# A change to a kernel

A Trainium2 kernel in raw Bass. Each change is traced through the code before it is run; then its result is given, and at the end why.

## The inputs

The reference program's inputs, by name, type and shape:

~~~text
x: float32 [8, 256, 128]
ctx_1024: float32 [8, 64, 128]
mask_SxS2_bk0: bool [256, 64]
L0_attn_Uq: float32 [8, 16, 32]
L0_attn_Vq: float32 [8, 32, 16]
L0_attn_bq: float32 [8, 16]
L0_attn_Uk: float32 [8, 16, 32]
L0_attn_Vk: float32 [8, 32, 16]
L0_attn_bk: float32 [8, 16]
L0_attn_Uv: float32 [8, 16, 32]
L0_attn_Vv: float32 [8, 32, 16]
L0_attn_bv: float32 [8, 16]
L0_xattn_Wq: float32 [128, 128]
L0_xattn_bq: float32 [128]
L0_xattn_Wk: float32 [128, 128]
L0_xattn_bk: float32 [128]
L0_xattn_Wv: float32 [128, 128]
L0_xattn_bv: float32 [128]
L0_xattn_Wo: float32 [128, 128]
L0_xattn_bo: float32 [128]
L0_ffn_router_w: float32 [8, 128]
L0_ffn_experts_bias: float32 [8]
L0_ffn_w1: float32 [8, 128, 256]
L0_ffn_w3: float32 [8, 128, 256]
L0_ffn_w2: float32 [8, 256, 128]
L0_ffn_sw1: float32 [1, 128, 256]
L0_ffn_sw3: float32 [1, 128, 256]
L0_ffn_sw2: float32 [1, 256, 128]
~~~

## The kernel

This version passes the check below. Parts that the changes do not touch are left out, as marked.

~~~python
from contextlib import ExitStack
import concourse.bass as bass
from concourse import mybir
from concourse.alu_op_type import AluOpType as ALU
F32 = mybir.dt.float32
BF16 = mybir.dt.bfloat16
U32 = mybir.dt.uint32
U8 = mybir.dt.uint8
ACT = mybir.ActivationFunctionType
AX_X = mybir.AxisListType.X
P = 128
B, S, D = 8, 256, 128
QT = S // P
NT = B * QT
H1, DH1, R1 = 8, 16, 32
H2, DH2, SK = 16, 8, 64
PAIRS = H2 // 2
E, HF = 8, 256
CH = HF // P
GT = 512
NG = B * S // GT
NE = E + 1
EPS = 1e-5
SCALE1 = 1.0 / DH1 ** 0.5
SCALE2 = 1.0 / DH2 ** 0.5
MASKED = -(2.0 ** 100)
TERMS = [3, 2, 1]
NTERM = sum(TERMS)
# ... lines 29 to 31 left out
C2 = SK
K2 = SK + NTERM * DH2
K2M = K2 + 2
SPLIT_STEPS = 3
LN_STEPS = 9
LN_STATS = 7
STAGES = 5
FIRST_FULL, LAST_FULL = STAGES, B - 1
N_STEPS = B + STAGES - 1
def pipeline(eng, step):
    def at(s):
        return [s - k if 0 <= s - k < B else None for k in range(STAGES)]
    for s in range(FIRST_FULL):
        step(at(s))
    with eng.Fori(FIRST_FULL, LAST_FULL + 1) as s:
        step([s - k for k in range(STAGES)])
    for s in range(LAST_FULL + 1, N_STEPS):
        step(at(s))
def on(b):
    return b is not None
def wait_alone(eng, sem, value, carrier):
    eng.wait_ge(sem, value)
    if not isinstance(value, int):
        eng.sem_inc(carrier, 1)
def decoder_kernel(nc, t):
    ctx = ExitStack()
    with ctx:
        def sb(name, shape, dt=F32):
            return ctx.enter_context(nc.sbuf_tensor(name, shape, dt))
        def pb(name, shape, dt=F32):
            return ctx.enter_context(nc.psum_tensor(name, shape, dt))
        def sem(name):
            return ctx.enter_context(nc.semaphore(name))
        ident = sb("ident", [P, P])
        identb = sb("identb", [P, P], BF16)
        headmask = sb("headmask", [P, 2, H1])
# ... lines 68 to 70 left out
        bqk = sb("bqk", [P, 2])
# ... lines 72 to 74 left out
        bx = sb("bx", [P, 3])
        ctxT = sb("ctxT", [P, B * SK])
        maskT = sb("maskT", [SK, S], U8)
# ... lines 78 to 80 left out
        xT = sb("xT", [P, S])
        xres = sb("xres", [P, NT, P])
        x1 = sb("x1", [P, QT, P])
        x2 = sb("x2", [P, QT, P])
        x2T = sb("x2T", [P, B * S])
        qk32 = sb("qk32", [P, 2 * S])
        qkparts = sb("qkparts", [P, 2, 3, S], BF16)
        qkrest = sb("qkrest", [P, 2 * S])
        q2_32 = sb("q2_32", [P, S])
# ... lines 90 to 98 left out
        v2cur = sb("v2cur", [P, PAIRS, 32])
        probs1 = sb("probs1", [P, H1, 2 * S])
        probs2 = sb("probs2", [P, 4, 2 * S])
        k2_32, k2rest = probs1[:, 0, :], probs1[:, 1, :]
        k2parts = probs1.bitcast(BF16)[:, 2:4, :].rearrange("p a q -> p (a q)")[:, 0:3 * B * SK]\
            .rearrange("p (a t) -> p a t", a=3)
        bdV, bdU = (probs2[:].rearrange("p a q -> p (a q)")[:, i * 6 * P:(i + 1) * 6 * P]
                    .rearrange("p (i c d) -> p i c d", i=3, c=2) for i in range(2))
        mx1 = sb("mx1", [P, QT, H1])
# ... lines 108 to 127 left out
        rs1 = sb("rs1", [P, QT])
        rs2 = sb("rs2", [P, QT])
        x1Ts = sb("x1Ts", [P, S])
        w1 = sb("w1", [P, NE, HF])
        w3 = sb("w3", [P, NE, HF])
        w2 = sb("w2", [P, NE, CH, P])
        rwT = sb("rwT", [P, E])
        ebB = sb("ebB", [P, E])
        iotaE = sb("iotaE", [P, E])
        logits = sb("logits", [P, NT, E])
        top = sb("top", [P, NT, 8])
        topi = sb("topi", [P, NT, 8], U32)
# ... lines 140 to 145 left out
        hid, silu = probs1[:, 0:2 * CH, :], probs1[:, 2 * CH:2 * CH + 2, :]
        acc = xres
        yout = probs2[:].rearrange("p a (m d) -> p (a m) d", d=P)
        st3 = sb("st3", [P, NT, 6])
        mv3 = sb("mv3", [P, NT, 2])
        ve3 = sb("ve3", [P, NT])
        rs3 = sb("rs3", [P, NT])
        nh3 = sb("nh3", [P, NT])
        ps_max = [pb(f"ps_max{i}", [P, 512]) for i in range(2)]
        ps_exp = [pb(f"ps_exp{i}", [P, 512]) for i in range(3)]
        ps_pv = pb("ps_pv", [P, 512])
        ps_in = pb("ps_in", [P, 512])
        ps_post = pb("ps_post", [P, 512])
        dram_qk = nc.dram_tensor("qk_parts", [B, 2, 3, P, S], BF16).ap()
        dram_q2 = nc.dram_tensor("q2_parts", [B, 3, P, S], BF16).ap()
        dram_k2 = nc.dram_tensor("k2_parts", [3, P, B * SK], BF16).ap()
        names = """loaded_low loaded_wx loaded_x loaded_xv loaded_res loaded_ffn
            consts_set ones_set bd_built w_ready w_kept k2_ready k2_kept k2_split k2_out k2_stacked v2_ready v2_kept
            mask_set rows_set rows_loaded res_set
            qk_ready qk_kept qk_split qk_out qk_stacked v_ready v_kept
# ... lines 166 to 175 left out
            def __init__(self, eng, name, base=0):
                self.eng, self.sem, self.base, self.k = eng, s[name], base, 0
            def inc(self, ins):
                ins.then_inc(self.sem, 1)
                self.k += 1
            def wait(self):
                wait_alone(self.eng, self.sem, self.base + self.k, s["carrier"])
            def then(self, ins):
                self.inc(ins)
                self.wait()
        def tiles_of(buf, b):
            return buf[:, bass.ds(b * QT, QT), :]
        def tokens_of(buf, b, n=S):
            return buf[:, bass.ds(b * n, n)]
        @block.sync
        def _(sp):
            def load(dst, src, name):
                sp.dma_start(dst, src).then_inc(s[name], 16)
            load(ident[:], t["ident"], "loaded_low")
            load(headmask[:], t["headmask"], "loaded_low")
            load(lowV[:], t["lowV"], "loaded_low")
            load(lowU[:], t["lowU"], "loaded_low")
            load(bqk[:], t["bqk"], "loaded_low")
            load(maskT[:], t["maskT"], "loaded_low")
            load(wx[:], t["wx"], "loaded_wx")
            load(bx[:], t["bx"], "loaded_wx")
            load(ctxT[:], t["ctxT"], "loaded_wx")
# ... lines 203 to 214 left out
            def stack_k(rows, parts, dh, name):
                at = 0
                for n in TERMS:
                    load(rows(at * dh, n * dh), parts[0:n].rearrange("a (d h) t -> (a d) (h t)", d=dh), name)
                    at += n
            def rows_of(buf, first=0):
                return lambda at, n: buf[first + at:first + at + n].rearrange("p h t -> p (h t)")
            load(xT[:], t["xT"][:, 0:S], "loaded_x")
            def step(b):
                b0, b1, b2, b3, b4 = b
                if on(b3):
                    wait_alone(sp, s["q2_out"], 16 * (b3 + 1), s["carrier"])
                    if on(b4):
                        wait_alone(sp, s["xsc_ready"], 4 * (b4 + 1), s["carrier"])
                    stack_q(rows_of(q2S, C2), dram_q2[b3], DH2, "q2_stacked")
                if on(b0):
                    wait_alone(sp, s["qk_ready"], b0 + 1, s["carrier"])
                    load(xT[:], t["xT"][:, bass.ds((b0 + 1) % B * S, S)], "loaded_x")
                if on(b0):
                    wait_alone(sp, s["qk_split"], SPLIT_STEPS * (b0 + 1), s["carrier"])
                    load(dram_qk[b0].rearrange("j a p t -> p (j a) t"),
                         qkparts[:].rearrange("p j a t -> p (j a) t"), "qk_out")
                if on(b1):
                    wait_alone(sp, s["mT_kept"], b1 + 1, s["carrier"])
                    load(qS[M1:M1 + 2, b1 % 2, :, :].rearrange("p h t -> p (h t)"), mrow1[:], "m_stacked")
                if on(b0):
                    wait_alone(sp, s["qk_out"], 16 * (b0 + 1), s["carrier"])
                    if not isinstance(b0, int) or b0 >= 2:
                        wait_alone(sp, s["sc_ready"], H1 * (b0 - 1), s["carrier"])
                    stack_q(rows_of(qS[:, b0 % 2]), dram_qk[b0, 0], DH1, "qk_stacked")
                    stack_k(rows_of(kS[:, b0 % 2]), dram_qk[b0, 1], DH1, "qk_stacked")
                if on(b0):
                    if on(b1):
                        wait_alone(sp, s["v_ready"], b1 + 1, s["carrier"])
                    load(xTv[:], t["xT"][:, bass.ds(b0 * S, S)], "loaded_xv")
                if on(b3):
                    wait_alone(sp, s["m2T_kept"], b3 + 1, s["carrier"])
                    load(q2S[K2:K2 + 2, :, :].rearrange("p h t -> p (h t)"), mrow2[:], "m2_stacked")
                if on(b2):
                    wait_alone(sp, s["q2_split"], SPLIT_STEPS * (b2 + 1), s["carrier"])
                    load(dram_q2[b2].rearrange("a p t -> p a t"), q2parts[:], "q2_out")
                if isinstance(b0, int) and b0 == 1:
                    sp.wait_ge(s["k2_split"], SPLIT_STEPS)
                    load(dram_k2.rearrange("a p t -> p a t"), k2parts, "k2_out")
                    sp.wait_ge(s["k2_out"], 16)
                    stack_k(rows_of(k2S, C2), dram_k2, DH2, "k2_stacked")
            pipeline(sp, step)
            outv = t["out"].rearrange("(n p) d -> p n d", p=P)
            for n in range(NT // 4):
                sp.wait_ge(s["ln3"], 4 + NT + 4 * (n + 1))
                load(outv[:, 4 * n:4 * n + 4, :], yout[:, 4 * n:4 * n + 4, :], "stored")
            sp.wait_ge(s["stored"], 16 * (NT // 4))
        @block.gpsimd
        def _(pool):
            g = nc.gpsimd
# ... lines 270 to 273 left out
            g.memset(neghalf[:], -0.5).then_inc(s["rows_set"], 1)
            g.memset(nh3[:], -0.5).then_inc(s["rows_set"], 1)
            g.memset(cw[:, :, E:NE], 1.0).then_inc(s["rows_set"], 1)
            def load_expert_weights(i):
                dst, routed, shared = ((w1, "w1", "sw1"), (w3, "w3", "sw3"), (w2, "w2", "sw2"))[i]
                pool.dma_start(dst[:, 0:E], t[routed]).then_inc(s["loaded_ffn"], 16)
                pool.dma_start(dst[:, E:NE], t[shared]).then_inc(s["loaded_ffn"], 16)
            def load_router():
                pool.dma_start(rwT[:], t["rwT"]).then_inc(s["loaded_ffn"], 16)
                pool.dma_start(ebB[:], t["ebias"].partition_broadcast(P)).then_inc(s["loaded_ffn"], 16)
                pool.dma_start(iotaE[:], t["iotaE"]).then_inc(s["loaded_ffn"], 16)
            def split(st, src, hi, mid, lo, rest):
                st.inc(g.tensor_tensor(mid, src, hi, ALU.subtract))
                st.then(g.tensor_tensor(rest, src, hi, ALU.subtract))
                st.then(g.tensor_tensor(lo, rest, mid, ALU.subtract))
            def split_k2():
                pool.wait_ge(s["k2_kept"], 2)
                split(Steps(pool, "k2_split"), k2_32, *(k2parts[:, a, :] for a in range(3)), k2rest)
            def add_value_bias():
                pool.wait_ge(s["loaded_res"], 48)
                g.tensor_tensor(xres[:], xres[:], bvB[:].unsqueeze(1).to_broadcast([P, NT, P]),
                                ALU.add).then_inc(s["res_set"], 1)
            def rstd(ln, name, b, mv, ve, rs):
                wait_alone(pool, s[ln], LN_STEPS * b + LN_STATS, s["carrier"])
                st = Steps(pool, name, 2 * b)
                st.then(g.tensor_scalar(ve[:], mv[:, :, 1], EPS, None, ALU.add))
                st.inc(g.tensor_tensor(rs[:], ve[:], neghalf[:], ALU.pow))
            def step(b):
                b0, b1, b2, b3, b4 = b
                if on(b0):
                    wait_alone(pool, s["qk_kept"], b0 + 1, s["carrier"])
                    wait_alone(pool, s["qk_out"], 16 * b0, s["carrier"])
                    split(Steps(pool, "qk_split", SPLIT_STEPS * b0), qk32[:].rearrange("p (j t) -> p j t", j=2),
                          *(qkparts[:, :, a, :] for a in range(3)), qkrest[:].rearrange("p (j t) -> p j t", j=2))
                    if isinstance(b0, int) and b0 == 0:
                        split_k2()
                        add_value_bias()
                    if isinstance(b0, int) and b0 in (1, 2, 3):
                        load_expert_weights(b0 - 1)
                        if b0 == 3:
                            load_router()
                if on(b2):
                    rstd("ln1", "rstd1", b2, mv1, ve1, rs1)
                if on(b4):
                    rstd("ln2", "rstd2", b4, mv2, ve2, rs2)
                if on(b2):
                    wait_alone(pool, s["ln1"], LN_STEPS * (b2 + 1), s["carrier"])
                    g.tensor_tensor(tiles_of(xres, b2), x1[:],
                                    boB[:].unsqueeze(1).to_broadcast([P, QT, P]), ALU.add).then_inc(s["res1"], 1)
                    wait_alone(pool, s["q2_kept"], 2 * (b2 + 1), s["carrier"])
                    wait_alone(pool, s["q2_out"], 16 * b2, s["carrier"])
                    split(Steps(pool, "q2_split", SPLIT_STEPS * b2), q2_32[:], *(q2parts[:, a, :] for a in range(3)),
                          q2rest[:])
                if on(b4):
                    wait_alone(pool, s["ln2"], LN_STEPS * (b4 + 1), s["carrier"])
                    g.tensor_copy(tiles_of(acc, b4), x2[:]).then_inc(s["acc_set"], 1)
            pipeline(pool, step)
            pool.wait_ge(s["ln3"], 4 + NT)
            st = Steps(pool, "rstd3")
            st.then(g.tensor_scalar(ve3[:], mv3[:, :, 1], EPS, None, ALU.add))
            st.inc(g.tensor_tensor(rs3[:], ve3[:], nh3[:], ALU.pow))
        @block.tensor
        def _(pe):
            mm = nc.tensor.matmul
# ... lines 338 to 353 left out
            def max_tile(b, i):
                if i >= 2:
                    pe.wait_ge(s["max_done"], H1 * b + i - 1)
                qt, hp = divmod(i, H1 // 2)
                for j in range(2):
                    h = 2 * hp + j
                    m = mm(ps_max[i % 2][:, j * S:(j + 1) * S], qS[0:K1, b % 2, h, qt * P:(qt + 1) * P],
                           kS[0:K1, b % 2, h, :], start=True, stop=True)
                m.then_inc(s["max_ready"], 1)
# ... lines 363 to 408 left out
            def transpose_heads(b, src, name):
                for qt in range(QT):
                    for g in range(2):
                        c = (qt * 2 + g) * P
                        m = tr(ps_post[:, c:c + P], src[:, g, qt * P:(qt + 1) * P], ident[:])
                m.then_inc(s[name], 1)
            def transpose_tiles(src, name):
                for qt in range(QT):
                    m = tr(ps_post[:, qt * P:(qt + 1) * P], src(qt), ident[:])
                m.then_inc(s[name], 1)
            def transpose_max(mneg, n, name):
                for qt in range(QT):
                    m = tr(ps_max[0].bitcast(BF16)[0:n, qt * P:(qt + 1) * P], mneg[:, qt, :], identb[:])
                m.then_inc(s[name], 1)
            def step(b):
# ... lines 424 to 450 left out
                if on(b2):
                    pe.wait_ge(s["o1_kept"], b2 + 1)
                    if not isinstance(b2, int) or b2 >= 1:
                        pe.wait_ge(s["q2_kept"], 2 * b2)
                    if on(b4):
                        pe.wait_ge(s["x2T_kept"], b4)
                    transpose_heads(b2, o1s, "o1T_ready")
                if on(b4):
                    xscore_tile(b4, 2)
# ... lines 460 to 468 left out
                    max_tile(b1, 6)
                if on(b4):
                    xpv_group(b4, 1)
                if on(b1):
                    max_tile(b1, 7)
                    if on(b0):
                        pe.wait_ge(s["qk_kept"], b0 + 1)
# ... lines 476 to 480 left out
                if on(b4):
                    pe.wait_ge(s["o2_kept"], b4 + 1)
                    if on(b2):
                        pe.wait_ge(s["ln1"], LN_STEPS * b2 + 2)
                    else:
                        pe.wait_ge(s["x2T_kept"], b4)
                    transpose_heads(b4, o2s, "o2T_ready")
                if on(b1):
                    pe.wait_ge(s["m_split"], 2 * (b1 + 1))
                    transpose_max(mneg1, 2 * H1, "mT_ready")
                if on(b3):
# ... lines 492 to 498 left out
                    pe.wait_ge(s["ln2"], LN_STEPS * b4 + 2)
                    transpose_tiles(lambda qt: att2[:, qt * H2:(qt + 1) * H2, :].rearrange("p h d -> p (h d)"),
                                    "att2T_ready")
                if on(b3):
                    if on(b1):
                        pe.wait_ge(s["mT_kept"], b1 + 1)
                    xmax_tile(b3, 1)
# ... lines 506 to 552 left out
                    pe.wait_ge(s["ln2"], LN_STEPS * (b4 + 1))
                    transpose_tiles(lambda qt: x2[:, qt, :], "x2T_ready")
            pipeline(pe, step)
            pe.wait_ge(s["x2T_kept"], B)
            pe.wait_ge(s["loaded_ffn"], 16 * 9)
            for n in range(NT):
                m = mm(ps_in[:, n * E:(n + 1) * E], x2T[:, n * P:(n + 1) * P], rwT[:], start=True, stop=True)
            m.then_inc(s["lg_ready"], 1)
            up = [(ps_exp[0], ps_exp[1]), (ps_exp[2], ps_pv)]
            down = [ps_max[0], ps_max[1]]
            def up_unit(g, u):
                gate, lin = up[u % 2]
                if not (isinstance(g, int) and u < 2):
                    pe.wait_ge(s["hid_done"], g * NE * CH + u - 1)
                e, c = divmod(u, CH)
                x = x2T[:, bass.ds(g * GT, GT)]
                mm(gate[:], w1[:, e, c * P:(c + 1) * P], x, start=True, stop=True)
                mm(lin[:], w3[:, e, c * P:(c + 1) * P], x, start=True, stop=True).then_inc(s["up_ready"], 1)
            def down_unit(g, e):
                n = g * NE + e
                pe.wait_ge(s["hid_done"], (n + 1) * CH)
                if not (isinstance(g, int) and e < 2):
                    pe.wait_ge(s["acc_done"], n - 1)
                for q in range(GT // P):
                    for c in range(CH):
                        m = mm(down[e % 2][:, q * P:(q + 1) * P], hid[:, (e % 2) * CH + c, q * P:(q + 1) * P],
                               w2[:, e, c, :], start=c == 0, stop=c == CH - 1)
                m.then_inc(s["down_ready"], 1)
            def group(g):
                for e in range(NE):
                    for c in range(CH):
                        up_unit(g, e * CH + c)
                    if e >= 1:
                        down_unit(g, e - 1)
                down_unit(g, NE - 1)
            group(0)
            with pe.Fori(1, NG) as g:
                group(g)
        @block.scalar
        def _(act):
            a = nc.scalar.activation
            def copy(out, in_, name, bias=None):
                if bias is None:
                    a(out, in_, ACT.Copy).then_inc(s[name], 1)
                else:
                    a(out, in_, ACT.Identity, bias=bias).then_inc(s[name], 1)
            act.wait_ge(s["w_ready"], 1)
            copy(wqkv[:].rearrange("p i d -> p (i d)"), ps_in[:, 0:3 * P], "w_kept")
            def exp1(b, h):
                act.wait_ge(s["sc_ready"], H1 * b + h + 1)
                a(probs1[:, h, :], ps_exp[(4 + h) % 3][:], ACT.Exp, scale=SCALE1).then_inc(s["exp_done"], 1)
            def step(b):
                b0, b1, b2, b3, b4 = b
                if on(b0):
                    act.wait_ge(s["qk_ready"], b0 + 1)
                    act.wait_ge(s["qk_split"], SPLIT_STEPS * b0)
                    act.wait_ge(s["qk_out"], 16 * b0)
                    for j in range(2):
                        a(qk32[:, j * S:(j + 1) * S], ps_in[:, j * S:(j + 1) * S], ACT.Identity, bias=bqk[:, j:j + 1])
                        m = a(qkparts[:, j, 0, :], ps_in[:, j * S:(j + 1) * S], ACT.Identity, bias=bqk[:, j:j + 1])
                    m.then_inc(s["qk_kept"], 1)
                    if isinstance(b0, int) and b0 == 0:
                        act.wait_ge(s["k2_ready"], 1)
                        copy(k2_32, ps_post[:], "k2_kept", bx[:, 1:2])
                        copy(k2parts[:, 0, :], ps_post[:], "k2_kept", bx[:, 1:2])
                if on(b2):
                    act.wait_ge(s["pv1_done"], 2 * (b2 + 1))
                    copy(o1s[:].rearrange("p g q -> p (g q)"), ps_pv[:], "o1_kept")
                if on(b4):
                    for i in range(4):
                        act.wait_ge(s["xsc_ready"], 4 * b4 + i + 1)
                        a(probs2[:, i, :], ps_exp[i % 3][:], ACT.Exp, scale=SCALE2).then_inc(s["xexp_done"], 1)
                if on(b4):
                    act.wait_ge(s["pv2_done"], 2 * (b4 + 1))
                    copy(o2s[:].rearrange("p g q -> p (g q)"), ps_pv[:], "o2_kept")
                if on(b1):
                    act.wait_ge(s["mT_ready"], b1 + 1)
                    act.wait_ge(s["m_stacked"], 16 * b1)
                    copy(mrow1[:], ps_max[0].bitcast(BF16)[0:2 * H1, 0:S], "mT_kept")
                if on(b4):
                    act.wait_ge(s["att2T_ready"], b4 + 1)
                    copy(att2T[:], ps_post[:, 0:S], "att2T_kept", bx[:, 2:3])
                if on(b1):
                    if isinstance(b1, int) and b1 == 0:
                        act.wait_ge(s["k2_out"], 16)
                    for h in range(4):
                        exp1(b1, h)
                if on(b2):
                    act.wait_ge(s["x1T_ready"], b2 + 1)
                    copy(x1Ts[:], ps_post[:, 0:S], "x1T_kept")
                if on(b1):
                    exp1(b1, 4)
                    exp1(b1, 5)
                if on(b2):
                    act.wait_ge(s["q2_ready"], b2 + 1)
                    act.wait_ge(s["q2_split"], SPLIT_STEPS * b2)
                    act.wait_ge(s["q2_out"], 16 * b2)
                    copy(q2_32[:], ps_post[:, S:2 * S], "q2_kept", bx[:, 0:1])
                    copy(q2parts[:, 0, :], ps_post[:, S:2 * S], "q2_kept", bx[:, 0:1])
                if on(b3):
                    act.wait_ge(s["m2T_ready"], b3 + 1)
                    act.wait_ge(s["m2_stacked"], 16 * b3)
                    copy(mrow2[:], ps_max[0].bitcast(BF16)[0:2 * H2, 0:S], "m2T_kept")
                if on(b1):
                    exp1(b1, 6)
                    exp1(b1, 7)
                if on(b4):
                    act.wait_ge(s["x2T_ready"], b4 + 1)
                    copy(tokens_of(x2T, b4), ps_post[:, 0:S], "x2T_kept")
            pipeline(act, step)
            act.wait_ge(s["route"], 2 * NT + 2)
            a(rw[:, :, 1], gap[:], ACT.Exp).then_inc(s["gap_exp"], 1)
            gates = [ps_exp[0], ps_exp[2]]
            def silus(g):
                for u in range(NE * CH):
                    act.wait_ge(s["up_ready"], g * NE * CH + u + 1)
                    if not (isinstance(g, int) and u < 2):
                        act.wait_ge(s["hid_done"], g * NE * CH + u - 1)
                    a(silu[:, u % 2, :], gates[u % 2][:], ACT.Silu).then_inc(s["silu_done"], 1)
# ... lines 672 to 674 left out
        @block.vector
        def _(dve):
            v = nc.vector
            dve.wait_ge(s["loaded_low"], 96)
            for i in range(3):
                for c in range(2):
                    mask = headmask[:, c, :].unsqueeze(2).to_broadcast([P, H1, DH1])
                    for dst, src in ((bdV, lowV), (bdU, lowU)):
                        order = "p (d h) -> p h d" if dst is bdU and i < 2 else "p (h d) -> p h d"
                        v.tensor_tensor(dst[:, i, c, :].rearrange(order, h=H1),
                                        src[:, i, c, :].unsqueeze(1).to_broadcast([P, H1, DH1]), mask,
                                        ALU.mult).then_inc(s["bd_built"], 1)
            v.tensor_copy(identb[:], ident[:]).then_inc(s["consts_set"], 1)
            v.tensor_scalar(maskneg[:], maskT[:], 0.0, MASKED, ALU.is_equal, ALU.mult).then_inc(s["consts_set"], 1)
            dve.wait_ge(s["consts_set"], 2)
            v.tensor_copy(q2S[0:SK, :, :], maskneg[:].unsqueeze(1).to_broadcast([SK, H2, S]))\
# ... lines 691 to 702 left out
            def max_tile(b, i):
                dve.wait_ge(s["max_ready"], H1 * b + i + 1)
                qt, hp = divmod(i, H1 // 2)
                v.tensor_reduce(mx1[:, qt, 2 * hp:2 * hp + 2], ps_max[i % 2][:].rearrange("p (h k) -> p h k", h=2),
                                AX_X, ALU.max).then_inc(s["max_done"], 1)
# ... lines 708 to 729 left out
            def apply_norm(st, x, b, y, mv, rs):
                for qt in range(QT):
                    st.inc(v.tensor_scalar(x[:, qt, :], y[:, qt, :], mv[:, qt, 0:1], rs[:, qt:qt + 1],
                                           ALU.subtract, ALU.mult))
            def step(b):
# ... lines 735 to 783 left out
                if on(b4):
                    dve.wait_ge(s["rstd2"], 2 * (b4 + 1))
                    apply_norm(ln2, x2, b4, y2, mv2, rs2)
                if on(b3):
                    if on(b4):
                        dve.wait_ge(s["pv2_done"], 2 * (b4 + 1))
                    else:
                        dve.wait_ge(s["v2_kept"], 4)
                        dve.wait_ge(s["ones_set"], 2)
                    v.tensor_copy(k2cur[:], k2S[:, :, bass.ds(b3 * SK, SK)]).then_inc(s["k2cur_set"], 1)
                    v.tensor_copy(v2cur[:], v2aug[:, b3, :, :]).then_inc(s["v2cur_set"], 1)
            pipeline(dve, step)
            dve.wait_ge(s["lg_ready"], 1)
            r = Steps(dve, "route")
            r.then(v.tensor_tensor(logits[:], ps_in[:, 0:NT * E].rearrange("p (n e) -> p n e", e=E),
                                   ebB[:].unsqueeze(1).to_broadcast([P, NT, E]), ALU.add))
            for n in range(NT):
                r.inc(v.max(top[:, n, :], logits[:, n, :]))
            r.wait()
            for n in range(NT):
                r.inc(v.max_index(topi[:, n, :], top[:, n, :], logits[:, n, :]))
            r.inc(v.tensor_tensor(gap[:], top[:, :, 1], top[:, :, 0], ALU.subtract))
            r.wait()
            r.inc(v.tensor_copy(topf[:], topi[:, :, 0:2]))
# ... lines 808 to 818 left out
            def accumulate(g, e):
                dve.wait_ge(s["down_ready"], g * NE + e + 1)
                if not (isinstance(g, int) and e == 0):
                    dve.wait_ge(s["acc_done"], g * NE + e)
                for q in range(GT // P):
                    n = g * (GT // P) + q
                    m = v.scalar_tensor_tensor(acc[:, n, :], down[e % 2][:, q * P:(q + 1) * P], cw[:, n, e:e + 1],
                                               acc[:, n, :], ALU.mult, ALU.add)
                m.then_inc(s["acc_done"], 1)
            def products(g):
                for e in range(NE):
                    if not (isinstance(g, int) and e < 2):
                        dve.wait_ge(s["down_ready"], g * NE + e - 1)
                    for c in range(CH):
                        dve.wait_ge(s["silu_done"], (g * NE + e) * CH + c + 1)
                        v.tensor_tensor(hid[:, (e % 2) * CH + c, :], silu[:, c, :], lins[c][:], ALU.mult)\
                            .then_inc(s["hid_done"], 1)
                    if e >= 1:
                        accumulate(g, e - 1)
                accumulate(g, NE - 1)
            dve.wait_ge(s["acc_set"], B)
            products(0)
            with dve.Fori(1, NG) as g:
                products(g)
            dve.wait_ge(s["acc_done"], NE * NG)
            ln3 = Steps(dve, "ln3")
            for n in range(NT):
                m = v.bn_stats(st3[:, n, :], acc[:, n, :])
                if n % 4 == 3:
                    ln3.inc(m)
            ln3.wait()
            for n in range(NT):
                ln3.inc(v.bn_aggr(mv3[:, n, :], st3[:, n, :]))
            dve.wait_ge(s["rstd3"], 2)
            for n in range(NT):
                ln3.inc(v.tensor_scalar(yout[:, n, :], acc[:, n, :], mv3[:, n, 0:1], rs3[:, n:n + 1],
                                        ALU.subtract, ALU.mult))
def kernel(**inputs):
    import numpy as np
    import concourse.bacc as bacc
# ... lines 859 to 862 left out
    def rows(w):
        return w.reshape(2, P, DH1).transpose(1, 0, 2)
# ... lines 865 to 877 left out
    a["maskT"] = c(i["mask_SxS2_bk0"].T)
    a["rwT"] = c(i["L0_ffn_router_w"].T)
    a["ebias"] = c(i["L0_ffn_experts_bias"])
    for n, src in (("w1", "w1"), ("w3", "w3"), ("sw1", "sw1"), ("sw3", "sw3")):
        a[n] = c(i["L0_ffn_" + src].transpose(1, 0, 2))
    for n in ("w2", "sw2"):
        w = i["L0_ffn_" + n]
        a[n] = c(w.reshape(w.shape[0], CH, P, D).transpose(2, 0, 1, 3))
# ... lines 886 to 892 left out
    a["iotaE"] = np.tile(np.arange(E, dtype=f), (P, 1))
    nc = bacc.Bacc("TRN2", target_bir_lowering=False, num_devices=1)
    t = {n: nc.dram_tensor("in_" + n, v.shape, mybir.dt.from_np(v.dtype), kind="ExternalInput").ap()
         for n, v in a.items()}
    t["out"] = nc.dram_tensor("out", [B * S, D], F32, kind="ExternalOutput").ap()
# ... lines 898 to 901 left out
~~~

## The check

Each version is built for the chip and then run in the instruction-level simulator with its race detector on. The run must end, and the outputs must be finite and agree with the reference within bounds. A version can fail by a data race, a semaphore race, a deadlock, NaN or inf, wrong values, a read of memory that it has not written, or a refusal by the build. The simulator fills memory that was never written with NaN and refuses most reads of bytes that still belong to an earlier tile.

## Change 1, to the kernel above

~~~diff
--- before.py
+++ after.py
@@ -3,6 +3,7 @@
 from concourse import mybir
 from concourse.alu_op_type import AluOpType as ALU
 F32 = mybir.dt.float32
+F32R = mybir.dt.float32r
 BF16 = mybir.dt.bfloat16
 U32 = mybir.dt.uint32
 U8 = mybir.dt.uint8
@@ -19,6 +20,7 @@
 CH = HF // P
 GT = 512
 NG = B * S // GT
+GQ = GT // P
 NE = E + 1
 EPS = 1e-5
 SCALE1 = 1.0 / DH1 ** 0.5
@@ -32,9 +34,11 @@
 C2 = SK
 K2 = SK + NTERM * DH2
 K2M = K2 + 2
+ROUTE_GAP = 2 * NT + 3
 SPLIT_STEPS = 3
 LN_STEPS = 9
 LN_STATS = 7
+LN3_STEPS = 3 * GQ
 STAGES = 5
 FIRST_FULL, LAST_FULL = STAGES, B - 1
 N_STEPS = B + STAGES - 1
@@ -49,6 +53,8 @@
         step(at(s))
 def on(b):
     return b is not None
+def last_step(b4):
+    return isinstance(b4, int) and b4 == B - 1
 def wait_alone(eng, sem, value, carrier):
     eng.wait_ge(sem, value)
     if not isinstance(value, int):
@@ -83,6 +89,8 @@
         x1 = sb("x1", [P, QT, P])
         x2 = sb("x2", [P, QT, P])
         x2T = sb("x2T", [P, B * S])
+        x2Th = sb("x2Th", [P, B * S], F32R)
+        x2Tl = sb("x2Tl", [P, B * S], F32R)
         qk32 = sb("qk32", [P, 2 * S])
         qkparts = sb("qkparts", [P, 2, 3, S], BF16)
         qkrest = sb("qkrest", [P, 2 * S])
@@ -99,9 +107,9 @@
         v2cur = sb("v2cur", [P, PAIRS, 32])
         probs1 = sb("probs1", [P, H1, 2 * S])
         probs2 = sb("probs2", [P, 4, 2 * S])
-        k2_32, k2rest = probs1[:, 0, :], probs1[:, 1, :]
-        k2parts = probs1.bitcast(BF16)[:, 2:4, :].rearrange("p a q -> p (a q)")[:, 0:3 * B * SK]\
-            .rearrange("p (a t) -> p a t", a=3)
+        k2_32 = sb("k2_32", [P, B * SK])
+        k2rest = sb("k2rest", [P, B * SK])
+        k2parts = sb("k2parts", [P, 3, B * SK], BF16)
         bdV, bdU = (probs2[:].rearrange("p a q -> p (a q)")[:, i * 6 * P:(i + 1) * 6 * P]
                     .rearrange("p (i c d) -> p i c d", i=3, c=2) for i in range(2))
         mx1 = sb("mx1", [P, QT, H1])
@@ -128,8 +136,9 @@
         rs1 = sb("rs1", [P, QT])
         rs2 = sb("rs2", [P, QT])
         x1Ts = sb("x1Ts", [P, S])
-        w1 = sb("w1", [P, NE, HF])
-        w3 = sb("w3", [P, NE, HF])
+        w13 = sb("w13", [P, 3, 2, HF])
+        w13h = sb("w13h", [P, NE, 2, HF], F32R)
+        w13l = sb("w13l", [P, NE, 2, HF], F32R)
         w2 = sb("w2", [P, NE, CH, P])
         rwT = sb("rwT", [P, E])
         ebB = sb("ebB", [P, E])
@@ -146,11 +155,11 @@
         hid, silu = probs1[:, 0:2 * CH, :], probs1[:, 2 * CH:2 * CH + 2, :]
         acc = xres
         yout = probs2[:].rearrange("p a (m d) -> p (a m) d", d=P)
-        st3 = sb("st3", [P, NT, 6])
-        mv3 = sb("mv3", [P, NT, 2])
-        ve3 = sb("ve3", [P, NT])
-        rs3 = sb("rs3", [P, NT])
-        nh3 = sb("nh3", [P, NT])
+        st3 = sb("st3", [P, GQ, 6])
+        mv3 = sb("mv3", [P, GQ, 2])
+        ve3 = sb("ve3", [P, GQ])
+        rs3 = sb("rs3", [P, GQ])
+        nh3 = sb("nh3", [P, GQ])
         ps_max = [pb(f"ps_max{i}", [P, 512]) for i in range(2)]
         ps_exp = [pb(f"ps_exp{i}", [P, 512]) for i in range(3)]
         ps_pv = pb("ps_pv", [P, 512])
@@ -159,7 +168,7 @@
         dram_qk = nc.dram_tensor("qk_parts", [B, 2, 3, P, S], BF16).ap()
         dram_q2 = nc.dram_tensor("q2_parts", [B, 3, P, S], BF16).ap()
         dram_k2 = nc.dram_tensor("k2_parts", [3, P, B * SK], BF16).ap()
-        names = """loaded_low loaded_wx loaded_x loaded_xv loaded_res loaded_ffn
+        names = """loaded_low loaded_bqk loaded_ident w_split x2T_split loaded_wx loaded_x loaded_xv loaded_res loaded_ffn loaded_shared loaded_router w_high
             consts_set ones_set bd_built w_ready w_kept k2_ready k2_kept k2_split k2_out k2_stacked v2_ready v2_kept
             mask_set rows_set rows_loaded res_set
             qk_ready qk_kept qk_split qk_out qk_stacked v_ready v_kept
@@ -191,12 +200,13 @@
         def _(sp):
             def load(dst, src, name):
                 sp.dma_start(dst, src).then_inc(s[name], 16)
-            load(ident[:], t["ident"], "loaded_low")
-            load(headmask[:], t["headmask"], "loaded_low")
             load(lowV[:], t["lowV"], "loaded_low")
             load(lowU[:], t["lowU"], "loaded_low")
-            load(bqk[:], t["bqk"], "loaded_low")
-            load(maskT[:], t["maskT"], "loaded_low")
+            load(headmask[:], t["headmask"], "loaded_low")
+            load(bqk[:], t["bqk"], "loaded_bqk")
+            load(xT[:], t["xT"][:, 0:S], "loaded_x")
+            load(ident[:], t["ident"], "loaded_ident")
+            load(maskT[:], t["maskT"], "loaded_ident")
             load(wx[:], t["wx"], "loaded_wx")
             load(bx[:], t["bx"], "loaded_wx")
             load(ctxT[:], t["ctxT"], "loaded_wx")
@@ -219,7 +229,6 @@
                     at += n
             def rows_of(buf, first=0):
                 return lambda at, n: buf[first + at:first + at + n].rearrange("p h t -> p (h t)")
-            load(xT[:], t["xT"][:, 0:S], "loaded_x")
             def step(b):
                 b0, b1, b2, b3, b4 = b
                 if on(b3):
@@ -255,15 +264,15 @@
                     load(dram_q2[b2].rearrange("a p t -> p a t"), q2parts[:], "q2_out")
                 if isinstance(b0, int) and b0 == 1:
                     sp.wait_ge(s["k2_split"], SPLIT_STEPS)
-                    load(dram_k2.rearrange("a p t -> p a t"), k2parts, "k2_out")
+                    load(dram_k2.rearrange("a p t -> p a t"), k2parts[:], "k2_out")
                     sp.wait_ge(s["k2_out"], 16)
                     stack_k(rows_of(k2S, C2), dram_k2, DH2, "k2_stacked")
             pipeline(sp, step)
             outv = t["out"].rearrange("(n p) d -> p n d", p=P)
-            for n in range(NT // 4):
-                sp.wait_ge(s["ln3"], 4 + NT + 4 * (n + 1))
-                load(outv[:, 4 * n:4 * n + 4, :], yout[:, 4 * n:4 * n + 4, :], "stored")
-            sp.wait_ge(s["stored"], 16 * (NT // 4))
+            with sp.Fori(0, NG) as g:
+                wait_alone(sp, s["ln3"], LN3_STEPS * (g + 1), s["carrier"])
+                load(outv[:, bass.ds(g * GQ, GQ), :], yout[:, bass.ds(g * GQ, GQ), :], "stored")
+            sp.wait_ge(s["stored"], 16 * NG)
         @block.gpsimd
         def _(pool):
             g = nc.gpsimd
@@ -274,21 +283,22 @@
             g.memset(neghalf[:], -0.5).then_inc(s["rows_set"], 1)
             g.memset(nh3[:], -0.5).then_inc(s["rows_set"], 1)
             g.memset(cw[:, :, E:NE], 1.0).then_inc(s["rows_set"], 1)
-            def load_expert_weights(i):
-                dst, routed, shared = ((w1, "w1", "sw1"), (w3, "w3", "sw3"), (w2, "w2", "sw2"))[i]
-                pool.dma_start(dst[:, 0:E], t[routed]).then_inc(s["loaded_ffn"], 16)
-                pool.dma_start(dst[:, E:NE], t[shared]).then_inc(s["loaded_ffn"], 16)
-            def load_router():
-                pool.dma_start(rwT[:], t["rwT"]).then_inc(s["loaded_ffn"], 16)
-                pool.dma_start(ebB[:], t["ebias"].partition_broadcast(P)).then_inc(s["loaded_ffn"], 16)
-                pool.dma_start(iotaE[:], t["iotaE"]).then_inc(s["loaded_ffn"], 16)
+            def load_expert(e, slot, w13_src, w2_src, name):
+                pool.dma_start(w13[:, slot], w13_src).then_inc(s[name], 16)
+                pool.dma_start(w2[:, e], w2_src).then_inc(s[name], 16)
+            def split_expert(e, slot, k):
+                wait_alone(pool, s["w_high"], k + 1, s["carrier"])
+                g.tensor_tensor(w13l[:, e], w13[:, slot], w13h[:, e], ALU.subtract).then_inc(s["w_split"], 1)
+            pool.dma_start(rwT[:], t["rwT"]).then_inc(s["loaded_router"], 16)
+            pool.dma_start(ebB[:], t["ebias"].partition_broadcast(P)).then_inc(s["loaded_router"], 16)
+            pool.dma_start(iotaE[:], t["iotaE"]).then_inc(s["loaded_router"], 16)
             def split(st, src, hi, mid, lo, rest):
                 st.inc(g.tensor_tensor(mid, src, hi, ALU.subtract))
                 st.then(g.tensor_tensor(rest, src, hi, ALU.subtract))
                 st.then(g.tensor_tensor(lo, rest, mid, ALU.subtract))
             def split_k2():
                 pool.wait_ge(s["k2_kept"], 2)
-                split(Steps(pool, "k2_split"), k2_32, *(k2parts[:, a, :] for a in range(3)), k2rest)
+                split(Steps(pool, "k2_split"), k2_32[:], *(k2parts[:, a, :] for a in range(3)), k2rest[:])
             def add_value_bias():
                 pool.wait_ge(s["loaded_res"], 48)
                 g.tensor_tensor(xres[:], xres[:], bvB[:].unsqueeze(1).to_broadcast([P, NT, P]),
@@ -307,11 +317,12 @@
                           *(qkparts[:, :, a, :] for a in range(3)), qkrest[:].rearrange("p (j t) -> p j t", j=2))
                     if isinstance(b0, int) and b0 == 0:
                         split_k2()
+                    if isinstance(b0, int) and b0 == 1:
                         add_value_bias()
-                    if isinstance(b0, int) and b0 in (1, 2, 3):
-                        load_expert_weights(b0 - 1)
-                        if b0 == 3:
-                            load_router()
+                        load_expert(E, 2, t["sw13"][:, 0], t["sw2"][:, 0], "loaded_shared")
+                    if not isinstance(b0, int) or b0 >= 1:
+                        wait_alone(pool, s["loaded_ffn"], 32 * b0, s["carrier"])
+                    load_expert(b0, b0 % 2, t["w13"][:, b0], t["w2"][:, b0], "loaded_ffn")
                 if on(b2):
                     rstd("ln1", "rstd1", b2, mv1, ve1, rs1)
                 if on(b4):
@@ -327,11 +338,20 @@
                 if on(b4):
                     wait_alone(pool, s["ln2"], LN_STEPS * (b4 + 1), s["carrier"])
                     g.tensor_copy(tiles_of(acc, b4), x2[:]).then_inc(s["acc_set"], 1)
+                if on(b1):
+                    split_expert(b1, b1 % 2, b1)
+                elif isinstance(b2, int) and b2 == B - 1:
+                    split_expert(E, 2, E)
+                if on(b4):
+                    wait_alone(pool, s["x2T_kept"], 2 * (b4 + 1), s["carrier"])
+                    g.tensor_tensor(tokens_of(x2Tl, b4), tokens_of(x2T, b4), tokens_of(x2Th, b4),
+                                    ALU.subtract).then_inc(s["x2T_split"], 1)
             pipeline(pool, step)
-            pool.wait_ge(s["ln3"], 4 + NT)
-            st = Steps(pool, "rstd3")
-            st.then(g.tensor_scalar(ve3[:], mv3[:, :, 1], EPS, None, ALU.add))
-            st.inc(g.tensor_tensor(rs3[:], ve3[:], nh3[:], ALU.pow))
+            with pool.Fori(0, NG) as i:
+                wait_alone(pool, s["ln3"], LN3_STEPS * i + 2 * GQ, s["carrier"])
+                st = Steps(pool, "rstd3", 2 * i)
+                st.then(g.tensor_scalar(ve3[:], mv3[:, :, 1], EPS, None, ALU.add))
+                st.inc(g.tensor_tensor(rs3[:], ve3[:], nh3[:], ALU.pow))
         @block.tensor
         def _(pe):
             mm = nc.tensor.matmul
@@ -412,6 +432,10 @@
                         c = (qt * 2 + g) * P
                         m = tr(ps_post[:, c:c + P], src[:, g, qt * P:(qt + 1) * P], ident[:])
                 m.then_inc(s[name], 1)
+            def router(n0, n1):
+                for n in range(n0, n1):
+                    m = mm(ps_in[:, n * E:(n + 1) * E], x2T[:, n * P:(n + 1) * P], rwT[:], start=True, stop=True)
+                m.then_inc(s["lg_ready"], 1)
             def transpose_tiles(src, name):
                 for qt in range(QT):
                     m = tr(ps_post[:, qt * P:(qt + 1) * P], src(qt), ident[:])
@@ -453,7 +477,7 @@
                     if not isinstance(b2, int) or b2 >= 1:
                         pe.wait_ge(s["q2_kept"], 2 * b2)
                     if on(b4):
-                        pe.wait_ge(s["x2T_kept"], b4)
+                        pe.wait_ge(s["x2T_kept"], 2 * b4)
                     transpose_heads(b2, o1s, "o1T_ready")
                 if on(b4):
                     xscore_tile(b4, 2)
@@ -469,6 +493,9 @@
                     max_tile(b1, 6)
                 if on(b4):
                     xpv_group(b4, 1)
+                if last_step(b4):
+                    pe.wait_ge(s["loaded_router"], 48)
+                    router(0, 5)
                 if on(b1):
                     max_tile(b1, 7)
                     if on(b0):
@@ -483,8 +510,10 @@
                     if on(b2):
                         pe.wait_ge(s["ln1"], LN_STEPS * b2 + 2)
                     else:
-                        pe.wait_ge(s["x2T_kept"], b4)
+                        pe.wait_ge(s["x2T_kept"], 2 * b4)
                     transpose_heads(b4, o2s, "o2T_ready")
+                if last_step(b4):
+                    router(5, 10)
                 if on(b1):
                     pe.wait_ge(s["m_split"], 2 * (b1 + 1))
                     transpose_max(mneg1, 2 * H1, "mT_ready")
@@ -499,6 +528,8 @@
                     pe.wait_ge(s["ln2"], LN_STEPS * b4 + 2)
                     transpose_tiles(lambda qt: att2[:, qt * H2:(qt + 1) * H2, :].rearrange("p h d -> p (h d)"),
                                     "att2T_ready")
+                if last_step(b4):
+                    router(10, NT - QT)
                 if on(b3):
                     if on(b1):
                         pe.wait_ge(s["mT_kept"], b1 + 1)
@@ -553,11 +584,9 @@
                     pe.wait_ge(s["ln2"], LN_STEPS * (b4 + 1))
                     transpose_tiles(lambda qt: x2[:, qt, :], "x2T_ready")
             pipeline(pe, step)
-            pe.wait_ge(s["x2T_kept"], B)
-            pe.wait_ge(s["loaded_ffn"], 16 * 9)
-            for n in range(NT):
-                m = mm(ps_in[:, n * E:(n + 1) * E], x2T[:, n * P:(n + 1) * P], rwT[:], start=True, stop=True)
-            m.then_inc(s["lg_ready"], 1)
+            pe.wait_ge(s["x2T_kept"], 2 * B)
+            pe.wait_ge(s["route"], 1)
+            router(NT - QT, NT)
             up = [(ps_exp[0], ps_exp[1]), (ps_exp[2], ps_pv)]
             down = [ps_max[0], ps_max[1]]
             def up_unit(g, u):
@@ -565,9 +594,11 @@
                 if not (isinstance(g, int) and u < 2):
                     pe.wait_ge(s["hid_done"], g * NE * CH + u - 1)
                 e, c = divmod(u, CH)
-                x = x2T[:, bass.ds(g * GT, GT)]
-                mm(gate[:], w1[:, e, c * P:(c + 1) * P], x, start=True, stop=True)
-                mm(lin[:], w3[:, e, c * P:(c + 1) * P], x, start=True, stop=True).then_inc(s["up_ready"], 1)
+                xh, xl = x2Th[:, bass.ds(g * GT, GT)], x2Tl[:, bass.ds(g * GT, GT)]
+                for i, out in ((0, gate), (1, lin)):
+                    for j, (w, x) in enumerate(((w13l, xh), (w13h, xl), (w13h, xh))):
+                        m = mm(out[:], w[:, e, i, c * P:(c + 1) * P], x, start=j == 0, stop=j == 2)
+                m.then_inc(s["up_ready"], 1)
             def down_unit(g, e):
                 n = g * NE + e
                 pe.wait_ge(s["hid_done"], (n + 1) * CH)
@@ -585,6 +616,10 @@
                     if e >= 1:
                         down_unit(g, e - 1)
                 down_unit(g, NE - 1)
+            pe.wait_ge(s["loaded_ffn"], 32 * E)
+            pe.wait_ge(s["loaded_shared"], 32)
+            pe.wait_ge(s["w_split"], NE)
+            pe.wait_ge(s["x2T_split"], B)
             group(0)
             with pe.Fori(1, NG) as g:
                 group(g)
@@ -598,6 +633,12 @@
                     a(out, in_, ACT.Identity, bias=bias).then_inc(s[name], 1)
             act.wait_ge(s["w_ready"], 1)
             copy(wqkv[:].rearrange("p i d -> p (i d)"), ps_in[:, 0:3 * P], "w_kept")
+            def high_part(e, slot, k):
+                if isinstance(k, int) and k == E:
+                    act.wait_ge(s["loaded_shared"], 32)
+                else:
+                    act.wait_ge(s["loaded_ffn"], 32 * (k + 1))
+                copy(w13h[:, e], w13[:, slot], "w_high")
             def exp1(b, h):
                 act.wait_ge(s["sc_ready"], H1 * b + h + 1)
                 a(probs1[:, h, :], ps_exp[(4 + h) % 3][:], ACT.Exp, scale=SCALE1).then_inc(s["exp_done"], 1)
@@ -613,7 +654,7 @@
                     m.then_inc(s["qk_kept"], 1)
                     if isinstance(b0, int) and b0 == 0:
                         act.wait_ge(s["k2_ready"], 1)
-                        copy(k2_32, ps_post[:], "k2_kept", bx[:, 1:2])
+                        copy(k2_32[:], ps_post[:], "k2_kept", bx[:, 1:2])
                         copy(k2parts[:, 0, :], ps_post[:], "k2_kept", bx[:, 1:2])
                 if on(b2):
                     act.wait_ge(s["pv1_done"], 2 * (b2 + 1))
@@ -633,8 +674,6 @@
                     act.wait_ge(s["att2T_ready"], b4 + 1)
                     copy(att2T[:], ps_post[:, 0:S], "att2T_kept", bx[:, 2:3])
                 if on(b1):
-                    if isinstance(b1, int) and b1 == 0:
-                        act.wait_ge(s["k2_out"], 16)
                     for h in range(4):
                         exp1(b1, h)
                 if on(b2):
@@ -659,8 +698,13 @@
                 if on(b4):
                     act.wait_ge(s["x2T_ready"], b4 + 1)
                     copy(tokens_of(x2T, b4), ps_post[:, 0:S], "x2T_kept")
+                    copy(tokens_of(x2Th, b4), ps_post[:, 0:S], "x2T_kept")
+                if on(b1):
+                    high_part(b1, b1 % 2, b1)
+                elif isinstance(b2, int) and b2 == B - 1:
+                    high_part(E, 2, E)
             pipeline(act, step)
-            act.wait_ge(s["route"], 2 * NT + 2)
+            act.wait_ge(s["route"], ROUTE_GAP)
             a(rw[:, :, 1], gap[:], ACT.Exp).then_inc(s["gap_exp"], 1)
             gates = [ps_exp[0], ps_exp[2]]
             def silus(g):
@@ -675,7 +719,7 @@
         @block.vector
         def _(dve):
             v = nc.vector
-            dve.wait_ge(s["loaded_low"], 96)
+            dve.wait_ge(s["loaded_low"], 48)
             for i in range(3):
                 for c in range(2):
                     mask = headmask[:, c, :].unsqueeze(2).to_broadcast([P, H1, DH1])
@@ -684,6 +728,7 @@
                         v.tensor_tensor(dst[:, i, c, :].rearrange(order, h=H1),
                                         src[:, i, c, :].unsqueeze(1).to_broadcast([P, H1, DH1]), mask,
                                         ALU.mult).then_inc(s["bd_built"], 1)
+            dve.wait_ge(s["loaded_ident"], 32)
             v.tensor_copy(identb[:], ident[:]).then_inc(s["consts_set"], 1)
             v.tensor_scalar(maskneg[:], maskT[:], 0.0, MASKED, ALU.is_equal, ALU.mult).then_inc(s["consts_set"], 1)
             dve.wait_ge(s["consts_set"], 2)
@@ -784,6 +829,9 @@
                 if on(b4):
                     dve.wait_ge(s["rstd2"], 2 * (b4 + 1))
                     apply_norm(ln2, x2, b4, y2, mv2, rs2)
+                if last_step(b4):
+                    dve.wait_ge(s["loaded_router"], 48)
+                    rank_logits(r, 0, NT - QT)
                 if on(b3):
                     if on(b4):
                         dve.wait_ge(s["pv2_done"], 2 * (b4 + 1))
@@ -792,16 +840,18 @@
                         dve.wait_ge(s["ones_set"], 2)
                     v.tensor_copy(k2cur[:], k2S[:, :, bass.ds(b3 * SK, SK)]).then_inc(s["k2cur_set"], 1)
                     v.tensor_copy(v2cur[:], v2aug[:, b3, :, :]).then_inc(s["v2cur_set"], 1)
+            r = Steps(dve, "route")
+            def rank_logits(r, n0, n1):
+                dve.wait_ge(s["lg_ready"], 3 if n0 == 0 else 4)
+                r.then(v.tensor_tensor(logits[:, n0:n1, :], ps_in[:, n0 * E:n1 * E].rearrange("p (n e) -> p n e", e=E),
+                                       ebB[:].unsqueeze(1).to_broadcast([P, n1 - n0, E]), ALU.add))
+                for n in range(n0, n1):
+                    r.inc(v.max(top[:, n, :], logits[:, n, :]))
+                r.wait()
+                for n in range(n0, n1):
+                    r.inc(v.max_index(topi[:, n, :], top[:, n, :], logits[:, n, :]))
             pipeline(dve, step)
-            dve.wait_ge(s["lg_ready"], 1)
-            r = Steps(dve, "route")
-            r.then(v.tensor_tensor(logits[:], ps_in[:, 0:NT * E].rearrange("p (n e) -> p n e", e=E),
-                                   ebB[:].unsqueeze(1).to_broadcast([P, NT, E]), ALU.add))
-            for n in range(NT):
-                r.inc(v.max(top[:, n, :], logits[:, n, :]))
-            r.wait()
-            for n in range(NT):
-                r.inc(v.max_index(topi[:, n, :], top[:, n, :], logits[:, n, :]))
+            rank_logits(r, NT - QT, NT)
             r.inc(v.tensor_tensor(gap[:], top[:, :, 1], top[:, :, 0], ALU.subtract))
             r.wait()
             r.inc(v.tensor_copy(topf[:], topi[:, :, 0:2]))
@@ -825,6 +875,18 @@
                     m = v.scalar_tensor_tensor(acc[:, n, :], down[e % 2][:, q * P:(q + 1) * P], cw[:, n, e:e + 1],
                                                acc[:, n, :], ALU.mult, ALU.add)
                 m.then_inc(s["acc_done"], 1)
+            def last_norm(g):
+                ln3 = Steps(dve, "ln3", LN3_STEPS * g)
+                wait_alone(dve, s["acc_done"], NE * (g + 1), s["carrier"])
+                for q in range(GQ):
+                    ln3.inc(v.bn_stats(st3[:, q, :], acc[:, g * GQ + q, :]))
+                ln3.wait()
+                for q in range(GQ):
+                    ln3.inc(v.bn_aggr(mv3[:, q, :], st3[:, q, :]))
+                wait_alone(dve, s["rstd3"], 2 * (g + 1), s["carrier"])
+                for q in range(GQ):
+                    ln3.inc(v.tensor_scalar(yout[:, g * GQ + q, :], acc[:, g * GQ + q, :], mv3[:, q, 0:1],
+                                            rs3[:, q:q + 1], ALU.subtract, ALU.mult))
             def products(g):
                 for e in range(NE):
                     if not (isinstance(g, int) and e < 2):
@@ -835,24 +897,14 @@
                             .then_inc(s["hid_done"], 1)
                     if e >= 1:
                         accumulate(g, e - 1)
+                    if e == 2 and not isinstance(g, int):
+                        last_norm(g - 1)
                 accumulate(g, NE - 1)
             dve.wait_ge(s["acc_set"], B)
             products(0)
             with dve.Fori(1, NG) as g:
                 products(g)
-            dve.wait_ge(s["acc_done"], NE * NG)
-            ln3 = Steps(dve, "ln3")
-            for n in range(NT):
-                m = v.bn_stats(st3[:, n, :], acc[:, n, :])
-                if n % 4 == 3:
-                    ln3.inc(m)
-            ln3.wait()
-            for n in range(NT):
-                ln3.inc(v.bn_aggr(mv3[:, n, :], st3[:, n, :]))
-            dve.wait_ge(s["rstd3"], 2)
-            for n in range(NT):
-                ln3.inc(v.tensor_scalar(yout[:, n, :], acc[:, n, :], mv3[:, n, 0:1], rs3[:, n:n + 1],
-                                        ALU.subtract, ALU.mult))
+            last_norm(NG - 1)
 def kernel(**inputs):
     import numpy as np
     import concourse.bacc as bacc
@@ -878,8 +930,8 @@
     a["maskT"] = c(i["mask_SxS2_bk0"].T)
     a["rwT"] = c(i["L0_ffn_router_w"].T)
     a["ebias"] = c(i["L0_ffn_experts_bias"])
-    for n, src in (("w1", "w1"), ("w3", "w3"), ("sw1", "sw1"), ("sw3", "sw3")):
-        a[n] = c(i["L0_ffn_" + src].transpose(1, 0, 2))
+    for n in ("", "s"):
+        a[n + "w13"] = c(np.stack([i["L0_ffn_" + n + w].transpose(1, 0, 2) for w in ("w1", "w3")], axis=2))
     for n in ("w2", "sw2"):
         w = i["L0_ffn_" + n]
         a[n] = c(w.reshape(w.shape[0], CH, P, D).transpose(2, 0, 1, 3))
~~~

### Trace

1. The diff, hunk by hunk.
 - Constants: adds F32R, `GQ` = 4, `ROUTE_GAP` = 35, `LN3_STEPS` = 12, `last_step`.
 - SBUF: adds `x2Th`, `x2Tl`, own `k2_32`, `k2rest`, `k2parts`, `w13` (3 slots), `w13h`, `w13l`; removes `w1`, `w3`; `st3`, `mv3`, `ve3`, `rs3`, `nh3` shrink to 4 tiles.
 - Semaphores: `loaded_bqk`, `loaded_ident`, `w_split`, `x2T_split`, `loaded_shared`, `loaded_router`, `w_high`.
 - SP: start loads reordered and split over three semaphores; `xT` load earlier; store becomes a loop over `g`.
 - Pool: one expert per step, low parts of weights and of `x2T`, router loads first, `rstd3` per group.
 - PE: router in four parts on `ps_in`, three-term up matmuls, new waits before `group(0)`.
 - ACT: `high_part`, `x2Th` copy, `k2_out` wait removed, gap wait 35.
 - DVE: `loaded_low` 48, `loaded_ident` 32, `rank_logits`, `last_norm`.
 - Host: `w13` and `sw13` stacked.

2. Space. Growth: `x2Th` and `x2Tl` 16384 bytes, `w13` 6144, `w13h` and `w13l` 36864 against 18432 removed, K2 buffers 2048 + 2048 + 3072. Net about 48128 bytes a partition. The full total cannot be formed because allocations are left out. The large visible ones (`x2T` 8192, `xres` 8192, `probs1` 16384, `probs2` 8192, `w2` 9216) give no sign of an overflow.

3. Expert slots. Step 0 loads expert 0 into slot 0, step 1 expert 1 into slot 1 after `loaded_ffn` >= 32, step 2 expert 2 into slot 0 after 64. Does expert 2 overwrite slot 0 while it is read? ACT reads it in step 1 (`high_part(0, 0, 0)`, `w_high` 1), and Pool waits for `w_high` 1 in `split_expert`. Pool's own read comes before the step-2 `qk_split` operations. The Q7 cores are not barred from running apart, but completion of a later instruction needs all eight cores, and each core takes its queue in order. `split` waits for `qk_split` 9 before the load is issued. That closes the slot reuse. At s = 7, expert 7 uses slot 1; expert 5 was split at s = 6.

4. The shared expert loads into slot 2 at b0 = 1. At s = 9, b1 is None and b2 = 7, so `high_part(E, 2, E)` waits for `loaded_shared` 32, then `w_high` reaches 9. Pool makes `w_split` 9 = `NE`. The loads count 32 * 8 = 256 = `32 * E`, and PE waits for both weight semaphores. `w13h` is written before `w13l`, and both before `group(0)`.

5. Doubled `x2T_kept`. At s = 10 (b4 = 6) the else branch waits for 12, and at s = 11 for 14. Pool waits for `2 * (b4 + 1)`, which covers `x2T` and `x2Th`. `x2T_split` reaches 8 = B. `ps_post` is therefore not rewritten before both ACT reads end.

6. Router at s = 11. `router(0, 5)` reads batches 0 to 2; the wait for 12 in step 10 covers them. `router(5, 10)` follows the wait for 14, and `router(10, 14)` reads up to batch 6. `router(14, 16)` follows `x2T_kept` 16 and `route` 1. Does the last write hit `ps_in` while DVE reads it? The first read increments `route` to 1, and PE waits for that. Some lines within the b4 part of `step` are left out, so nothing is concluded about other uses of `ps_in` there.

7. Route count: 1 + 14 + 14 = 29, then 1 + 2 + 2 = 34, and gap makes 35 = `ROUTE_GAP`. `lg_ready` reaches 3, then 4. `rank_logits` is defined before `pipeline(dve, step)`, so the name exists when called.

8. `last_norm`. Group 0: stats to 4, aggr to 8, output to 12. Pool waits for `12 * i + 8`, giving 8, 20, 32, 44; SP waits for 12, 24, 36, 48. Could group 1's statistics overwrite `mv3` still read by Pool? DVE waits for `rstd3` 2 before group 0's outputs, so Pool had finished. Could Pool overwrite `rs3` early? It waits for 20, past the outputs at 12. In the loop `last_norm(g - 1)` runs after e = 2, and `last_norm(3)` closes the sequence. `yout` lies in `probs2`, whose attention readers finished before `acc_set` B. This sequence closes.

9. F32R operands. ACT writes `x2Th` and `w13h`, Pool writes `x2Tl` and `w13l` from SBUF only, so Pool never touches PSUM. Each bank takes three matmuls with `start` on j = 0 and `stop` on j = 2, one group per 2 KiB bank. The Trainium skill does not state a producer rule for this dtype; the declared output dtypes match it.

10. K2 buffers. `k2parts` no longer shares bytes with `probs1`, so the removed wait `act.wait_ge(s["k2_out"], 16)` protected nothing else there. SP still waits for `k2_split` 3 before reading.

11. Start loads. The old DVE wait for 96 on `loaded_low` covered ident, headmask, lowV, lowU, bqk and maskT. ACT inherited it: DVE increments `bd_built`, the preparation leads to `w_ready`, and ACT waits for `w_ready`. Now the wait for 48 covers only lowV, lowU and headmask. `ident` and `maskT` get `dve.wait_ge(s["loaded_ident"], 32)` before `identb`; PE's later transposes follow DVE's maxima, which come after that wait.

12. Who waits for `bqk`? Its load is `load(bqk[:], t["bqk"], "loaded_bqk")`. The semaphore appears only in `names` and in this load. An omitted line cannot wait for it, because omitted lines are unchanged and the old kernel has no such name. The first read is `a(qk32[:, j * S:(j + 1) * S], ps_in[...], ACT.Identity, bias=bqk[:, j:j + 1])` at b0 = 0. Its waits are `w_ready` 1, `qk_ready` 1, `qk_split` 0 and `qk_out` 0.

13. Could `qk_ready` carry the order? It follows the `xT` load, issued after the `bqk` load on the same SP queue. `wait_ge` on `loaded_x` counts only the `xT` transfer. The Trainium skill's page "DMA: Bandwidth & Descriptors" says completion is not FIFO per issuing engine, and names the completion semaphore as the ordering an author has. The same page calls the increment strongly ordered behind earlier writes on its own SDMA engine, so two 128-partition transfers may well land in order in practice. No wait on `bqk`'s own completion expresses this, however. `loaded_ident` and `loaded_wx` cover other transfers and do not replace it.

14. Weighing. The weights, router, `x2T` parts and last norm close by count. The fault met first is at the first ACT step: the DMA write of `bqk` and the ACT bias read have no completion wait between them, on every schedule. The values may still come out right if the small load lands early, but the race detector is forecast to report the pair as a data race. The remaining doubt is whether it credits the later `xT` completion with ordering `bqk`.

Verdict before the run: it fails with a data race (chance of passing: 10 in 100).

### Result

The version passed the check.

## Why change 1 passed

A near version failed with a semaphore race:

~~~text
SemaphoreRace: Activation (I-2722) waits for semaphore $109 loaded_ffn >= 32, which can be met by Pool (I-386) (incremented it to 16), Pool (I-387) (incremented it to 32) and also by Pool (I-399) (incremented it to 48), Pool (I-400) (incremented it to 64): on hardware the wait may pass after either.
~~~

From that version to this one:

~~~diff
--- before.py
+++ after.py
@@ -321,4 +321,6 @@
                         add_value_bias()
                         load_expert(E, 2, t["sw13"][:, 0], t["sw2"][:, 0], "loaded_shared")
+                    if not isinstance(b0, int) or b0 >= 1:
+                        wait_alone(pool, s["loaded_ffn"], 32 * b0, s["carrier"])
                     load_expert(b0, b0 % 2, t["w13"][:, b0], t["w2"][:, b0], "loaded_ffn")
                 if on(b2):
~~~

The riskiest count is `loaded_ffn`, one semaphore for every routed expert. At b0 = 0, `load_expert` adds 16 for `w13` and 16 for `w2`. At s = 1, Activation's `high_part(0, 0, 0)` waits for 32 while Pool is due to load expert 1 on the same semaphore.

In the near version Pool issues those loads without waiting on `loaded_ffn`. The message names the result: Activation I-2722 waits for 32, which I-386 and I-387 should supply, but I-399 and I-400 can also raise the count. The message states the rule: the wait may pass after either pair. The page "DMA: Bandwidth & Descriptors" gives the chip reason: engines finish independently, so increments of a later DMA can fill the count of an earlier one.

The differing line is `wait_alone(pool, s["loaded_ffn"], 32 * b0, s["carrier"])`. Pool now waits for 32 before expert 1, 64 before expert 2, and 160 at b0 = 5 in the loop. Activation waits for `32 * (k + 1)` with k = b1 = b0 - 1, the same value, so no later increment exists until that count is met. The shared expert is kept apart on `loaded_shared`.

The pass settles nothing about the chip.

The trace in hindsight. Step 13 went wrong. It set aside the strongly ordered increment and assumed that only a wait on `loaded_bqk` could order `bqk[:, j:j + 1]`. `load(bqk[:], t["bqk"], "loaded_bqk")` stands before `load(xT[:], t["xT"][:, 0:S], "loaded_x")` on one SP queue. Both have 128 partitions, so the page's rule gives k = 16 for each, on the same engines. Each engine's increment lands after that engine's earlier writes, so a full `loaded_x` covers `bqk`. The page's example of non-FIFO completion is a later DMA that uses fewer engines, k = 1 after k = 16. That the checker credits this same chain is likely: the pass shows no report and names no reason. Step 14 rests on step 13 and falls with it.

Step 3 quoted the new `loaded_ffn` wait only for slot reuse and never asked which DMAs could meet Activation's wait for 32. Comparing `32 * b0` with `32 * (k + 1)` would have shown the line's purpose.

To carry over. When successive DMAs share a semaphore and a wait counts only the earlier ones, check that the later ones are issued after that wait or after the full earlier count. When a load loses its own wait, check whether a later load on the same queue, spread over the same engines, is waited for in full before calling it a race.
